# A change to a kernel

A Trainium2 kernel in raw Bass. Each change is traced through the code before it is run; then its result is given, and at the end why.

## The inputs

The reference program's inputs, by name, type and shape:

~~~text
x: float32 [64, 32, 512]
itok_B_0_7: int32 [64]
itok_B_2182_4065: int32 [64]
_lenS: int32 [64]
L0_cond_W_sess: float32 [8, 32, 64]
L0_cond_b_sess: float32 [8, 64]
L0_cond_W2: float32 [64, 32]
L0_cond_b2: float32 [32]
L0_ffn_A: float32 [4, 16, 512]
L0_ffn_B: float32 [4, 512, 16]
L0_ffn_Wr: float32 [4, 512]
L1_cond_W: float32 [512, 512]
L1_cond_Wr: float32 [8, 512]
L1_cond_A: float32 [8, 16, 512]
L1_cond_B: float32 [8, 512, 16]
L1_ffn_W_base: float32 [512, 512]
L1_ffn_b_base: float32 [512]
L1_ffn_enc0: float32 [32, 512]
L1_ffn_enc1: float32 [8, 512]
L1_ffn_coefs0: float32 [3, 512, 32]
L1_ffn_coefs1: float32 [3, 512, 8]
L1_ffn_mask0: bool [3, 512, 32]
L1_ffn_mask1: bool [3, 512, 8]
~~~

## The kernel

This version passes the check below. Parts that the changes do not touch are left out, as marked.

~~~python
from contextlib import ExitStack
import numpy as np
import concourse.bass as bass
from concourse import mybir
class Tile:
    def __init__(self, n, c, ring, total):
        self.n, self.c, self.ring, self.total = n, c, ring, total
        self.slot = c % ring
    def __add__(self, d):
        return Tile(self.n, self.c + d, self.ring, self.total)
    def __sub__(self, d):
        return self + (-d)
    @property
    def real(self):
        return self.n is not None or 0 <= self.c < self.total
    def count(self, per_tile=1, more=0):
        if self.n is None:
            return per_tile * self.c + more
        return self.n * (per_tile * self.ring) + (per_tile * self.c + more)
    def round(self, per_round, more=0):
        if self.n is None:
            return per_round * (self.c // self.ring) + more
        return self.n * per_round + (per_round * (self.c // self.ring) + more)
    def after(self, d):
        return self.n is not None or self.c >= d
def run_tiles(eng, ring, total, first, last, body, head=None):
    head = head or 2 * ring - 1
    rounds = (total - 2 - head) // ring
    stop = head + rounds * ring
    for c in range(first, head):
        body(Tile(None, c, ring, total))
    with eng.Fori(0, rounds) as n:
        for c in range(head, head + ring):
            body(Tile(n, c, ring, total))
    for c in range(stop, last + 1):
        body(Tile(None, c, ring, total))
def adaln_ffn(nc, x, session_ids, seq_lens, channel_counts, W_sess, b_sess, W2, b2, A0, B0, Wr0,
# ... lines 38 to 40 left out
    ALU = mybir.AluOpType
    ACT = mybir.ActivationFunctionType
    X = mybir.AxisListType.X
    ds = bass.ds
    NB, C, T = x.shape
    S, _, H = W_sess.shape
    P = 128
    QB = P // C
    NT = NB // QB
    NC = T // P
    E0, R = A0.shape[0], A0.shape[1]
    E1 = A1.shape[0]
    D = T
    K0, K1 = E0 * R, E1 * R
    NM = K0 + E0
    R0, R1 = enc0.shape[0], enc1.shape[0]
    RE = R0 + R1
    NE = coefs0.shape[0]
    L1C = K1 + E1
    NX = L1C + D
    HX = NX // 2
    OA = HX - L1C
    LANG_BIAS, SCALE0, SCALE1, NEG = 5.0, 4.0, 2.0, -3.0e38
    WARM_UP, KEEP_UP = 12, 6
    HP = P // 2
# ... lines 66 to 69 left out
    with ctx:
        def sb(name, shape, dt=fp32):
            return ctx.enter_context(nc.sbuf_tensor(name, shape, dt))
        def sem(name):
            return ctx.enter_context(nc.semaphore(name))
        bank = [ctx.enter_context(nc.psum_tensor(f"bank{k}", [P, 512], fp32)) for k in range(8)]
# ... lines 76 to 110 left out
        enc = sb("enc", [P, D])
        coef = sb("coef", [P, NE * NC, RE])
        mask = sb("mask", [P, NE * NC, RE], u8)
        wsum = sb("wsum", [P, NC, P])
        g_t = sb("g_t", [P, D])
        w_h, w_l = (select[:, k * NB:(k + 1) * NB, :].rearrange("p b c -> p (b c)").rearrange("p (k n) -> p k n", k=NC)
                    for k in range(2))
        wb_h = sb("wb_h", [P, NC, D], f32r)
# ... lines 119 to 121 left out
        b0_t = sb("b0_t", [P, E0 * NC, R])
        b0_h = sb("b0_h", [P, NC, 2, K0], f32r)
        b0_l = sb("b0_l", [P, NC, 2, K0], f32r)
        b1_h = sb("b1_h", [P, NC, K1], f32r)
        b1_l = sb("b1_l", [P, NC, K1], f32r)
        mxh = sb("mxh", [P, NC, NX], f32r)
        mxl = sb("mxl", [P, NC, NX], f32r)
        bmh = sb("bmh", [P, NX], f32r)
        bml = sb("bml", [P, NX], f32r)
        m2h = sb("m2h", [P, D], f32r)
        m2l = sb("m2l", [P, D], f32r)
        bias_b = sb("bias_b", [P, D])
        xn = sb("xn", [P, 2, 2, T])
        xg = [sb(f"xg{k}", [P, 2, T], f32r) for k in range(2)]
        wg_up = [sb(f"wg_up{k}", [P, 2, QB // 2, H], f32r) for k in range(2)]
        wg_low = [sb(f"wg_low{k}", [P, QB // 2, H], f32r) for k in range(2)]
        hact = sb("hact", [P, 2, 2, T])
        ysum = sb("ysum", [P, 2, NC, QB, C])
        y0 = sb("y0", [P, 2, NC, QB, C])
        mid = sb("mid", [P, NT, NM])
        r0 = [sb(f"r0_{k}", [P, NT, E0]) for k in range(7)]
        s0 = [sb(f"s0_{k}", [P, NT]) for k in range(8)]
        gates0 = sb("gates0", [P, NT, E0])
        lang = sb("lang", [P, NT, E1])
        xs = dft_sb
        xth = [sb(f"xth{k}", [P, NC, P], f32r) for k in range(3)]
        xtl = [sb(f"xtl{k}", [P, NC, P], f32r) for k in range(3)]
        gm = sb("gm", [P, 3, 2, K0])
        gmt = [sb(f"gmt{k}", [P, P], f32r) for k in range(3)]
        gh = sb("gh", [P, 3, K1])
        ght_h = [sb(f"ght_h{k}", [P, P], f32r) for k in range(3)]
        ght_l = [sb(f"ght_l{k}", [P, P], f32r) for k in range(3)]
        r1 = [sb(f"r1_{k}", [P, E1]) for k in range(8)]
        s1 = [sb(f"s1_{k}", [P, 1]) for k in range(9)]
        o_sb = wbase_nat
        ids_in, lens_in, sess_in, bsess_in, w2_in, b2_in = map(sem, ("ids_in", "lens_in", "sess_in", "bsess_in", "w2_in", "b2_in"))
        routers_in, coef_in, dft_in, enc_in = map(sem, ("routers_in", "coef_in", "dft_in", "enc_in"))
        wbase_in, w_in, a1_in, b1_in, b0_in, bias_in = map(sem, ("wbase_in", "w_in", "a1_in", "b1_in", "b0_in", "bias_in"))
# ... lines 160 to 167 left out
        routersT_saved, wsum_step = sem("routersT_saved"), sem("wsum_step")
        w_h_ready, w_split, b1_split = sem("w_h_ready"), sem("w_split"), sem("b1_split")
        b0_split = [sem(f"b0_split{k}") for k in range(2)]
        wbh_saved = sem("wbh_saved")
        x1_in = [sem(f"x1_in{k}") for k in range(2)]
        xh_ready, xl_ready, wb_ready = sem("xh_ready"), sem("xl_ready"), sem("wb_ready")
        a_done, h_ready = sem("a_done"), sem("h_ready")
        y_done, ysum_ready, y0_ready = sem("y_done"), sem("ysum_ready"), sem("y0_ready")
        mid_done, mid_saved = sem("mid_done"), sem("mid_saved")
        g_done, g_saved, wb_done, wb_saved = sem("g_done"), sem("g_saved"), sem("wb_done"), sem("wb_saved")
        a1t_done, a1h_ready, a1l_ready, wr1_split = sem("a1t_done"), sem("a1h_ready"), sem("a1l_ready"), sem("wr1_split")
        m1_done, mx_ready, mxh_ready, mxl_ready = sem("m1_done"), sem("mx_ready"), sem("mxh_ready"), sem("mxl_ready")
        m2_done, m2h_ready, m2l_ready = sem("m2_done"), sem("m2h_ready"), sem("m2l_ready")
# ... lines 181 to 186 left out
        gh_ready, ght_done, ghth_ready, ghtl_ready = sem("gh_ready"), sem("ght_done"), sem("ghth_ready"), sem("ghtl_ready")
        out_done, out_saved, half_saved, gate1 = sem("out_done"), sem("out_saved"), sem("half_saved"), sem("gate1")
        stored = [sem(f"stored{k}") for k in range(3)]
        bank_a, bank_y, bank_mid = bank[0:2], bank[2:4], bank[4]
        slots = [(bank[0], bank[1]), (bank[2], bank[3]), (bank[4], bank[5])]
        bank_g, bank_x = bank[6], bank[7]
        bank_bm = bank[5], bank[3]
        bank_wb = bank[4:8]
        bank_small, bank_g_t, bank_a1 = bank[2], bank[3], bank[5]
        psum_hbias = bank_small[:, 0:NB]
        psum_routers = bank_small[:, NB:NB + NC * (NM + E1)].rearrange("p (k n) -> p k n", k=NC)
        def select_part(engine, k):
            n = NB // 2
            return engine.tensor_tensor(
                select[:, k * n:(k + 1) * n, :],
                id_sel[:, :, :].rearrange("p j b -> p (j b)")[:, k * n:(k + 1) * n].unsqueeze(2).to_broadcast([P, n, C]),
                delta[:, :].unsqueeze(1).to_broadcast([P, n, C]), ALU.mult)
        block = ctx.enter_context(nc.Block())
        @block.sync
        def _(sp):
            def load(t):
                if not t.real:
                    return
                if t.after(2):
                    sp.wait_ge(xl_ready, t.count(2, -2))
                for half in range(2):
                    sp.dma_start(xn[half * HP:(half + 1) * HP, t.slot, :, :],
                                 x_groups[:, ds(t.count(), 1), :, :].squeeze(1)).then_inc(x1_in[t.slot], 16)
            def double_w(first, last, doubled):
                for j in range(2):
                    here, there = slice(j * HP, (j + 1) * HP), slice((1 - j) * HP, (2 - j) * HP)
                    sp.dma_start(w_up[there, first:last, j, :], w_up[here, first:last, j, :]).then_inc(doubled, 16)
            sp.dma_start(id_b[:, :], session_ids.partition_broadcast(P)).then_inc(ids_in, 16)
            sp.dma_start(cc_b[:, :], channel_counts.partition_broadcast(P)).then_inc(ids_in, 16)
            sp.dma_start(w_sess[:, :, :], W_sess.rearrange("(j s) c h -> (s c) j h", j=2)).then_inc(sess_in, 16)
            load(Tile(None, 0, 2, NT))
            sp.dma_start(b_sess2[:, :, :], b_sess.unsqueeze(1).to_broadcast([S, 2, H])).then_inc(bsess_in, 16)
            sp.dma_start(routers[0:K0, :], A0.rearrange("e r t -> (e r) t")).then_inc(routers_in, 16)
            sp.dma_start(routers[K0:NM, :], Wr0).then_inc(routers_in, 16)
# ... lines 226 to 228 left out
            sp.wait_ge(zeroed, 8 + QB)
            sp.dma_start(w2_blk[0:H, 0:C], W2).then_inc(w2_in, 16)
            sp.dma_start(w2_blk[H:2 * H, C:2 * C], W2).then_inc(w2_in, 16)
            sp.dma_start(enc[0:R0, :], enc0).then_inc(enc_in, 16)
            sp.dma_start(enc[R0:RE, :], enc1).then_inc(enc_in, 16)
            sp.wait_ge(wsel_saved, 3)
            double_w(0, 4, first_doubled)
            load(Tile(None, 1, 2, NT))
            sp.wait_ge(wsel_saved, 12)
            double_w(4, NT, rest_doubled)
            load(Tile(None, 2, 2, NT))
            load(Tile(None, 3, 2, NT))
            load(Tile(None, 4, 2, NT))
            sp.dma_start(a1_nat[:, :], A1.rearrange("e r d -> (e r) d")).then_inc(a1_in, 16)
            for k in range(2):
                sp.dma_start(w_nat[:, k * NC // 2:(k + 1) * NC // 2, :],
                             W.rearrange("(k p) n -> p k n", p=P)[:, k * NC // 2:(k + 1) * NC // 2, :]).then_inc(w_in, 16)
                load(Tile(None, 5 + k, 2, NT))
            sp.dma_start(b1_t[:, :, :], B1.rearrange("e (k p) r -> p (e k) r", p=P)).then_inc(b1_in, 16)
            load(Tile(None, 7, 2, NT))
            sp.dma_start(b0_t[:, :, :], B0.rearrange("e (k p) r -> p (e k) r", p=P)).then_inc(b0_in, 16)
            sp.dma_start(bias_b[:, :], b_base.partition_broadcast(P)).then_inc(bias_in, 16)
            run_tiles(sp, 2, NT, 8, NT - 1, load, head=8)
            sp.wait_ge(g_done, 1)
            def load2(t):
                if not t.real:
                    return
                if t.after(3):
                    sp.wait_ge(xt_done, t.count(1, -2))
                sp.dma_start(xs[:, t.slot, :], x_tiles[:, ds(t.count(), 1), :].squeeze(1)).then_inc(x2_in[t.slot], 16)
            def store(t):
                if not t.real:
                    return
                sp.wait_ge(half_saved, t.count(1, 1))
                if t.n is None and t.c == NT - 1:
                    sp.dma_start(out_tiles[:, t.c, 0:OA], o_sb[:, t.slot, 0:OA]).then_inc(stored[t.slot], 16)
                    sp.wait_ge(out_saved, NT)
                    sp.dma_start(out_tiles[:, t.c, OA:D], o_sb[:, t.slot, OA:D]).then_inc(stored[t.slot], 16)
                    return
                sp.wait_ge(out_saved, t.count(1, 1))
                sp.dma_start(out_tiles[:, ds(t.count(), 1), :].squeeze(1), o_sb[:, t.slot, :]).then_inc(stored[t.slot], 16)
            def step(t):
                load2(t + 2)
                store(t - 2)
# ... lines 273 to 276 left out
        def _(pool):
# ... lines 278 to 308 left out
            def spread_w(t):
                if not t.real:
                    return
                if t.after(2):
                    pool.wait_ge(a_done, t.count(2, -2))
                if t.n is None and t.c == 0:
                    pool.wait_ge(pair_ready, 1)
                    pool.wait_ge(wsel_saved, 3)
                    pool.wait_ge(first_doubled, 32)
                if t.n is None and t.c == 3:
                    pool.wait_ge(wsel_saved, 12)
                    pool.wait_ge(rest_doubled, 32)
                up = [P, 2, QB // 2, H]
                g.tensor_tensor(wg_up[t.slot][:, :, :, :], w_up[:, ds(t.count(), 1), :, :].squeeze(1).unsqueeze(2).to_broadcast(up),
                                pair[:, :].unsqueeze(1).unsqueeze(3).to_broadcast(up), ALU.mult).then_inc(wb_ready, 1)
                low = [P, QB // 2, H]
                g.tensor_tensor(wg_low[t.slot][:, :, :], w_low[:, ds(t.count(), 1), :].to_broadcast(low),
                                pair[:, :].unsqueeze(2).to_broadcast(low), ALU.mult).then_inc(wb_ready, 1)
            def mask_y(t):
                if not t.real:
                    return
                pool.wait_ge(ysum_ready, t.count(1, 1))
                if t.after(2):
                    pool.wait_ge(mid_done, t.count(1, -1))
                g.tensor_tensor(y0[:, t.slot, :, :, :], ysum[:, t.slot, :, :, :],
                                t_mask[:, :, ds(t.count(QB), QB)].unsqueeze(3).to_broadcast([P, NC, QB, C]),
                                ALU.mult).then_inc(y0_ready, 1)
            def step(t):
                spread_w(t + 1)
                mask_y(t - 1)
            run_tiles(pool, 2, NT, -1, NT + 1, step)
            def gate_l0(t):
                if not t.real:
                    return
                if t.after(3):
                    pool.wait_ge(gmt_done, t.count(1, -2))
                shape = [P, 2, E0, R]
                g.tensor_tensor(gm[:, t.slot, :, :].rearrange("p a (e r) -> p a e r", e=E0),
                                mid[:, ds(t.count(), 1), 0:K0].rearrange("p a (e r) -> p a e r", e=E0).to_broadcast(shape),
                                gates0[:, ds(t.count(), 1), :].unsqueeze(3).to_broadcast(shape),
                                ALU.mult).then_inc(gm_ready, 1)
# ... lines 350 to 352 left out
        def _(act):
            a = nc.scalar
            act.wait_ge(consts, 5)
            a.activation(table[:, 0:1], p_col[:, :], ACT.Gelu).then_inc(table_used, 1)
            act.dma_start(wbase_nat[:, :, :], W_base.rearrange("(k p) n -> p k n", p=P)).then_inc(wbase_in, 16)
            for dst, src in ((coef, (coefs0, coefs1)), (mask, (mask0, mask1))):
                act.dma_start(dst[:, :, 0:R0], src[0].rearrange("e (k p) r -> p (e k) r", p=P)).then_inc(coef_in, 16)
                act.dma_start(dst[:, :, R0:RE], src[1].rearrange("e (k p) r -> p (e k) r", p=P)).then_inc(coef_in, 16)
            act.dma_start(dft_sb[:, :, :], dft.rearrange("(k p) n -> p k n", p=P)).then_inc(dft_in, 16)
            def split_x(t):
                act.wait_ge(x1_in[t.slot], t.round(32, 32))
                a.activation(xg[t.slot][:, :, :], xn[:, t.slot, :, :], ACT.Copy).then_inc(xh_ready, 1)
            def gelu(t):
                if (t + 2).real and not t.real:
                    split_x(t + 2)
                if not t.real:
                    return
                for j in range(2):
                    act.wait_ge(a_done, t.count(2, j + 1))
                    if t.after(2) and j == 0:
                        act.wait_ge(y_done, t.count(1, -1))
                    a.activation(hact[:, t.slot, j, :], bank_a[j][:, :], ACT.Gelu,
                                 bias=h_bias[:, ds(t.count(2, j), 1)]).then_inc(h_ready, 1)
                if (t + 2).real:
                    split_x(t + 2)
            def save_wsel(k):
                act.wait_ge(wsel_done, k + 1)
                four = slice(k * 4, (k + 1) * 4)
                gathered = bank[k][:, :].rearrange("p (g a h) -> p g a h", g=4, a=2)
                for j in range(2):
                    half = slice(j * HP, (j + 1) * HP)
                    a.activation(w_up[half, four, j, :], gathered[half, :, 0, :], ACT.Copy).then_inc(wsel_saved, 1)
                a.activation(w_low[:, four, :], gathered[:, :, 1, :], ACT.Copy).then_inc(wsel_saved, 1)
            split_x(Tile(None, 0, 2, NT))
            save_wsel(0)
            save_wsel(1)
            save_wsel(2)
            save_wsel(3)
            split_x(Tile(None, 1, 2, NT))
            act.wait_ge(small_done, 1)
            for k in range(2):
                a.activation(h_bias[k * H:(k + 1) * H, :], psum_hbias[k * H:(k + 1) * H, k:NB:2],
                             ACT.Copy).then_inc(hbias_saved, 1)
            act.wait_ge(hbias_saved, 2)
            act.wait_ge(g_done, 1)
            a.activation(g_t[:, :], bank_g_t[:, :], ACT.Copy).then_inc(g_saved, 1)
            gelu(Tile(None, 0, 2, NT))
            for m in range(NC):
                act.wait_ge(wb_done, m + 1)
                a.activation(wb_h[:, m, :], bank_wb[m][:, :], ACT.Copy).then_inc(wbh_saved, 1)
            gelu(Tile(None, 1, 2, NT))
            def gelu_and_w(t):
                gelu(t)
                if t.n is None and t.c >= NT - 2:
                    act.wait_ge(w_in, 32)
                    for k in range(2 * (t.c - NT + 2), 2 * (t.c - NT + 3)):
                        a.activation(w_h[:, k, :], w_nat[:, k, :], ACT.Copy).then_inc(w_h_ready, 1)
            run_tiles(act, 2, NT, 2, NT - 1, gelu_and_w)
            a.activation(table[:, 1:2], p_col[:, :], ACT.Sigmoid).then_inc(table_used, 1)
            act.wait_ge(a1t_done, 1)
            a.activation(mxh[:, :, 0:K1], bank_a1[:, :].rearrange("p (k n) -> p k n", k=NC), ACT.Copy).then_inc(a1h_ready, 1)
# ... lines 414 to 421 left out
            def step(t):
                u = t + 1
                if u.real:
                    act.wait_ge(xt_done, u.count(1, 1))
                    if u.after(3):
                        act.wait_ge(x_done, u.count(1, -2))
                    a.activation(xth[u.slot][:, :, :], bank_x[:, :].rearrange("p (k n) -> p k n", k=NC),
                                 ACT.Copy).then_inc(xth_ready, 1)
                u = t + 1
                if u.real:
                    act.wait_ge(gmt_done, u.count(1, 1))
                    a.activation(gmt[u.slot][:, :], bank_g[:, P:2 * P], ACT.Copy).then_inc(gmth_ready, 1)
                u = t - 1
                if u.real:
                    act.wait_ge(gap1_ready, u.count(1, 1))
                    a.activation(s1[5][:, :], s1[2][:, :], ACT.Sigmoid, scale=-1.0).then_inc(exp1_ready, 1)
                    a.activation(s1[6][:, :], s1[2][:, :], ACT.Sigmoid).then_inc(exp1_ready, 1)
                u = t - 1
                if u.real:
                    act.wait_ge(ght_done, u.count(1, 1))
                    if u.after(3):
                        act.wait_ge(out_done, u.count(2, -4))
                    a.activation(ght_h[u.slot][:, :], bank_g[:, 0:P], ACT.Copy).then_inc(ghth_ready, 1)
# ... lines 445 to 450 left out
        def _(dve):
# ... lines 452 to 482 left out
            def step(t):
                u = t + 1
                if u.real:
                    dve.wait_ge(xh_ready, u.count(1, 1))
                    for j in range(2):
                        low = slice((1 - j) * HP, (2 - j) * HP)
                        v.tensor_tensor(xg[u.slot][low, j, :], xn[low, u.slot, j, :], xg[u.slot][low, j, :].bitcast(fp32),
                                        ALU.subtract).then_inc(xl_ready, 1)
                u = t - 1
                if u.real:
                    dve.wait_ge(y_done, u.count(1, 1))
                    if u.after(2):
                        dve.wait_ge(y0_ready, u.count(1, -1))
                    v.tensor_tensor(ysum[:, u.slot, :, :, :].rearrange("p k b c -> p (k b) c"),
                                    bank_y[u.slot][:, :].rearrange("p (n c) -> p n c", c=C),
                                    b2_b[:, :].unsqueeze(1).to_broadcast([P, NC * QB, C]), ALU.add).then_inc(ysum_ready, 1)
                u = t - 2
                if u.real:
                    dve.wait_ge(mid_done, u.count(1, 1))
                    v.tensor_copy(mid[:, ds(u.count(), 1), :].squeeze(1), bank_mid[:, 0:NM]).then_inc(mid_saved, 1)
            step(Tile(None, -1, 2, NT))
            dve.wait_ge(coef_in, 64)
            v.tensor_tensor(coef[:, :, :], coef[:, :, :], mask[:, :, :], ALU.mult).then_inc(wsum_step, 1)
            dve.wait_ge(wsum_step, 1)
            dve.wait_ge(zeroed, 8 + QB)
            v.tensor_tensor(wsum[:, :, 0:RE], coef[:, 0:NC, :], coef[:, NC:2 * NC, :], ALU.add).then_inc(wsum_step, 1)
            for e in range(2, NE):
                dve.wait_ge(wsum_step, e)
                v.tensor_tensor(wsum[:, :, 0:RE], wsum[:, :, 0:RE], coef[:, e * NC:(e + 1) * NC, :], ALU.add).then_inc(wsum_step, 1)
            step(Tile(None, 0, 2, NT))
            dve.wait_ge(hbias_saved, 2)
            v.tensor_copy(routersT[:, :, :], psum_routers).then_inc(routersT_saved, 1)
            dve.wait_ge(lens_in, 16)
            for k in range(NC):
                v.tensor_scalar(t_mask[:, k, :], sl_b[:, :], t_col[:, k:k + 1], None, ALU.is_gt).then_inc(prep, 1)
            dve.wait_ge(b2_in, 16)
            step(Tile(None, 1, 2, NT))
            def wb_low(m):
                dve.wait_ge(wbh_saved, m + 1)
                v.tensor_tensor(wb_l[:, m, :], bank_wb[m][:, :], wb_h[:, m, :].bitcast(fp32), ALU.subtract).then_inc(wb_saved, 1)
            wb_low(0)
            def split_scaled(parts, src, scale, s):
                src = src[:, :, :].rearrange("p (e k) r -> p k e r", k=NC)
                high, low = (part.rearrange("p k (e r) -> p k e r", r=R) for part in parts)
                v.tensor_scalar(high, src, scale, None, ALU.mult).then_inc(s, 1)
                dve.wait_ge(s, 1)
                for k in range(NC):
                    v.scalar_tensor_tensor(low[:, k], src[:, k], scale, high[:, k].bitcast(fp32), ALU.mult,
                                           ALU.subtract).then_inc(s, 1)
            def step_and_weights(t):
                step(t)
                if t.n is None and 2 <= t.c < NC + 1:
                    wb_low(t.c - 1)
                if t.n is None and t.c in (NT - 2, NT - 1):
                    for k in range(2 * (t.c - NT + 2), 2 * (t.c - NT + 3)):
                        dve.wait_ge(w_h_ready, k + 1)
                        v.tensor_tensor(w_l[:, k, :], w_nat[:, k, :], w_h[:, k, :].bitcast(fp32), ALU.subtract).then_inc(w_split, 1)
                if t.n is None and t.c == NT - 3:
                    dve.wait_ge(b1_in, 16)
                    split_scaled((b1_h[:, :, :], b1_l[:, :, :]), b1_t, SCALE1, b1_split)
                if t.n is None and t.c == NT:
                    dve.wait_ge(b0_in, 16)
                    for k in range(2):
                        split_scaled((b0_h[:, :, k, :], b0_l[:, :, k, :]), b0_t, SCALE0, b0_split[k])
            run_tiles(dve, 2, NT, 2, NT + 1, step_and_weights, head=NC + 1)
            done = [0]
            def then(ins, s):
                done[0] += 1
                ins.then_inc(s, 1)
                dve.wait_ge(s, done[0])
# ... lines 553 to 556 left out
            def over(s):
                return s[:, :].unsqueeze(2).to_broadcast(wide)
            def first_max(values, top, eq, ranked, best, hot):
                then(v.tensor_reduce(top[:, :], values, X, ALU.max), route0)
                then(v.tensor_tensor(eq[:, :, :], values, over(top), ALU.is_equal), route0)
                then(v.tensor_tensor(ranked[:, :, :], eq[:, :, :], rev, ALU.mult), route0)
                then(v.tensor_reduce(best[:, :], ranked[:, :, :], X, ALU.max), route0)
                then(v.tensor_tensor(hot[:, :, :], ranked[:, :, :], over(best), ALU.is_equal), route0)
# ... lines 565 to 569 left out
            then(v.tensor_tensor(r0[5][:, :, :], r0[2][:, :, :], over(s0[5]), ALU.mult), route0)
            then(v.tensor_tensor(r0[6][:, :, :], r0[4][:, :, :], over(s0[6]), ALU.mult), route0)
            v.tensor_tensor(gates0[:, :, :], r0[5][:, :, :], r0[6][:, :, :], ALU.add).then_inc(gates0_ready, 1)
            v.tensor_copy(mxh[:, :, K1:L1C], routersT[:, :, NM:NM + E1]).then_inc(wr1_split, 1)
            dve.wait_ge(wr1_split, 1)
            v.tensor_tensor(mxl[:, :, K1:L1C], routersT[:, :, NM:NM + E1], mxh[:, :, K1:L1C].bitcast(fp32),
                            ALU.subtract).then_inc(wr1_split, 1)
# ... lines 577 to 601 left out
            def chained(u, steps):
                if u.real:
                    dve.wait_ge(route1, u.count(ROUTE1, steps))
            def output(u, h):
                if u.real:
                    dve.wait_ge(out_done, u.count(2, h + 1))
                    if u.after(3) and h == 0:
                        dve.wait_ge(stored[u.slot], u.round(16))
                    cols, src = ((slice(0, OA), slots[u.slot][0][:, L1C:HX]), (slice(OA, D), slots[u.slot][1][:, 0:HX]))[h]
                    v.tensor_tensor(o_sb[:, u.slot, cols], src, bias_b[:, cols], ALU.add).then_inc((half_saved, out_saved)[h], 1)
# ... lines 612 to 687 left out
        def _(pe):
            mm = nc.tensor.matmul
            def gather(first, last):
                for t in range(first, last):
                    for j in range(2):
                        done = mm(bank[t // 4][:, (t % 4) * 2 * H:(t % 4 + 1) * 2 * H],
                                  select[:, j * NB + t * QB:j * NB + (t + 1) * QB, :].rearrange("p b c -> p (b c)"),
                                  w_sess2[:, j, :, :].rearrange("p a h -> p (a h)"), start=(j == 0), stop=(j == 1))
                    if t % 4 == 3:
                        done.then_inc(wsel_done, 1)
# ... lines 698 to 717 left out
                last = nc.tensor.transpose(psum_routers[:, k, :], routers[:, k * P:(k + 1) * P], ident[0:n, 0:n])
            last.then_inc(small_done, 1)
            pe.wait_ge(dft_in, 16)
            pe.wait_ge(wsum_step, NE)
            pe.wait_ge(wsel_saved, 12)
            for k in range(NC):
                last = mm(bank_g_t[:, :], wsum[:, k, :], dft_sb[:, k, :], start=(k == 0), stop=(k == NC - 1))
            last.then_inc(g_done, 1)
            def step(t):
                u = t
                if u.real:
                    pe.wait_ge(xl_ready, u.count(2, 2))
                    pe.wait_ge(wb_ready, u.count(2, 2))
                    for j in range(2):
                        up = slice(j * HP, (j + 1) * HP)
                        if u.after(1):
                            pe.wait_ge(h_ready, u.count(2, j - 1))
                        else:
                            pe.wait_ge(wsel_saved, 3 * j + 3)
                        mm(bank_a[j][:, :], wg_up[u.slot][:, j, :, :].rearrange("p b h -> p (b h)"), xg[u.slot][:, j, :],
                           start=True, stop=False)
                        mm(bank_a[j][:, :], wg_low[u.slot][up, :, :].rearrange("p b h -> p (b h)"), xg[u.slot][up, j, :],
                           start=False, stop=True).then_inc(a_done, 1)
                u = t - 1
                if u.real:
                    if u.after(2):
                        pe.wait_ge(ysum_ready, u.count(1, -1))
                    elif u.c == 0:
                        pe.wait_ge(w2_in, 32)
                        pe.wait_ge(routersT_saved, 1)
                    else:
                        pe.wait_ge(g_saved, 1)
                    for j in range(2):
                        pe.wait_ge(h_ready, u.count(2, j + 1))
                        for k in range(NC):
                            last = mm(bank_y[u.slot][:, k * P + j * 2 * C:k * P + (j + 1) * 2 * C],
                                      hact[:, u.slot, j, k * P:(k + 1) * P], w2_blk[:, :], start=True, stop=True)
                    last.then_inc(y_done, 1)
                u = t - 2
                if u.real:
                    pe.wait_ge(y0_ready, u.count(1, 1))
                    if u.after(1):
                        pe.wait_ge(mid_saved, u.count())
                    if u.n is None and u.c == 0:
                        pe.wait_ge(wb_saved, 1)
                    for k in range(NC):
                        last = mm(bank_mid[:, 0:NM], y0[:, u.slot, k, :, :].rearrange("p b c -> p (b c)"),
                                  routersT[:, k, 0:NM], start=(k == 0), stop=(k == NC - 1))
                    last.then_inc(mid_done, 1)
            step(Tile(None, 0, 2, NT))
            pe.wait_ge(enc_in, 32)
            pe.wait_ge(g_saved, 1)
            for m in range(NC):
                mm(bank_wb[m][:, :], enc[:, m * P:(m + 1) * P], g_t[:, :], start=False, stop=True).then_inc(wb_done, 1)
            step(Tile(None, 1, 2, NT))
            run_tiles(pe, 2, NT, 2, NT, step)
            pe.wait_ge(a1_in, 16)
            pe.wait_ge(wb_saved, NC)
            for k in range(NC):
                last = nc.tensor.transpose(bank_a1[:, k * P:(k + 1) * P], a1_nat[:, k * P:(k + 1) * P], ident[:, :])
            last.then_inc(a1t_done, 1)
            def split_product(dst, lhs, rhs, cols, ready=None):
                parts = [(lhs[0], rhs[0]), (lhs[0], rhs[1]), (lhs[1], rhs[0])]
                for k in range(NC):
                    if ready is not None:
                        pe.wait_ge(ready, k + 1)
                    for part, (a, b) in enumerate(parts):
                        last = mm(dst, a(k), b[:, k, cols], start=(k == 0 and part == 0), stop=(k == NC - 1 and part == 2))
                return last
            def product_m1(d):
                at = slice(d * P, (d + 1) * P)
                split_product(bank[d][:, :], [lambda k, w=w: w[:, k, at] for w in (w_h, w_l)], (wb_h, wb_l),
                              slice(0, D), w_split).then_inc(m1_done, 1)
            product_m1(0)
            step(Tile(None, NT + 1, 2, NT))
            for d in range(1, NC):
                product_m1(d)
            pe.wait_ge(b1_split, 1 + NC)
# ... lines 796 to 872 left out
_INS = ["x", "itok_B_0_7", "itok_B_2182_4065", "_lenS", "L0_cond_W_sess", "L0_cond_b_sess", "L0_cond_W2", "L0_cond_b2",
        "L0_ffn_A", "L0_ffn_B", "L0_ffn_Wr", "L1_cond_W", "L1_cond_Wr", "L1_cond_A", "L1_cond_B", "L1_ffn_W_base",
        "L1_ffn_b_base", "L1_ffn_enc0", "L1_ffn_enc1", "L1_ffn_coefs0", "L1_ffn_coefs1", "L1_ffn_mask0", "L1_ffn_mask1"]
def half_irfft(n):
    t = np.arange(n)
    rows = [np.full(n, 1.0 / np.sqrt(n))]
    for m in range(1, (n - 1) // 2 + 1):
        angle = 2.0 * np.pi * ((m * t) % n) / n
        rows += [np.sqrt(2.0 / n) * np.cos(angle), np.sqrt(2.0 / n) * np.sin(angle)]
    if n % 2 == 0:
        rows.append(np.where(t % 2 == 0, 1.0, -1.0) / np.sqrt(n))
    return (0.5 * np.stack(rows)).astype(np.float32)
def kernel(**inputs):
# ... lines 886 to 893 left out
    args = [nc.dram_tensor(n, a.shape, mybir.dt.from_np(a.dtype), kind="ExternalInput").ap() for n, a in arrays.items()]
    out = nc.dram_tensor("out_0", arrays["in_x"].shape, mybir.dt.float32, kind="ExternalOutput").ap()
# ... lines 896 to 899 left out
~~~

## The check

Each version is built for the chip and then run in the instruction-level simulator with its race detector on. The run must end, and the outputs must be finite and agree with the reference within bounds. A version can fail by a data race, a semaphore race, a deadlock, NaN or inf, wrong values, a read of memory that it has not written, or a refusal by the build. The simulator fills memory that was never written with NaN and refuses most reads of bytes that still belong to an earlier tile.

## Change 1, to the kernel above

~~~diff
--- before.py
+++ after.py
@@ -112,7 +112,6 @@
         coef = sb("coef", [P, NE * NC, RE])
         mask = sb("mask", [P, NE * NC, RE], u8)
         wsum = sb("wsum", [P, NC, P])
-        g_t = sb("g_t", [P, D])
         w_h, w_l = (select[:, k * NB:(k + 1) * NB, :].rearrange("p b c -> p (b c)").rearrange("p (k n) -> p k n", k=NC)
                     for k in range(2))
         wb_h = sb("wb_h", [P, NC, D], f32r)
@@ -126,31 +125,30 @@
         b1_l = sb("b1_l", [P, NC, K1], f32r)
         mxh = sb("mxh", [P, NC, NX], f32r)
         mxl = sb("mxl", [P, NC, NX], f32r)
+        enc_up, enc_low, g_parts = (mxl[:, k, 0:D] for k in range(3))
         bmh = sb("bmh", [P, NX], f32r)
         bml = sb("bml", [P, NX], f32r)
         m2h = sb("m2h", [P, D], f32r)
         m2l = sb("m2l", [P, D], f32r)
         bias_b = sb("bias_b", [P, D])
-        xn = sb("xn", [P, 2, 2, T])
-        xg = [sb(f"xg{k}", [P, 2, T], f32r) for k in range(2)]
-        wg_up = [sb(f"wg_up{k}", [P, 2, QB // 2, H], f32r) for k in range(2)]
-        wg_low = [sb(f"wg_low{k}", [P, QB // 2, H], f32r) for k in range(2)]
-        hact = sb("hact", [P, 2, 2, T])
-        ysum = sb("ysum", [P, 2, NC, QB, C])
-        y0 = sb("y0", [P, 2, NC, QB, C])
+        xn = sb("xn", [P, 3, 2, T])
+        xg = [sb(f"xg{k}", [P, 2, T], f32r) for k in range(3)]
+        wg_up = [sb(f"wg_up{k}", [P, 2, QB // 2, H], f32r) for k in range(3)]
+        wg_low = [sb(f"wg_low{k}", [P, QB // 2, H], f32r) for k in range(3)]
+        hact = sb("hact", [P, 3, 2, T])
+        ysum = sb("ysum", [P, 3, NC, QB, C])
+        y0 = sb("y0", [P, 3, NC, QB, C])
         mid = sb("mid", [P, NT, NM])
         r0 = [sb(f"r0_{k}", [P, NT, E0]) for k in range(7)]
         s0 = [sb(f"s0_{k}", [P, NT]) for k in range(8)]
         gates0 = sb("gates0", [P, NT, E0])
         lang = sb("lang", [P, NT, E1])
         xs = dft_sb
-        xth = [sb(f"xth{k}", [P, NC, P], f32r) for k in range(3)]
-        xtl = [sb(f"xtl{k}", [P, NC, P], f32r) for k in range(3)]
+        xth, xtl = ([buf[:, part, :].rearrange("p (k n) -> p k n", k=NC) for buf in xg] for part in range(2))
         gm = sb("gm", [P, 3, 2, K0])
-        gmt = [sb(f"gmt{k}", [P, P], f32r) for k in range(3)]
+        gmt = [buf[:, :, :].rearrange("p b h -> p (b h)") for buf in wg_low]
         gh = sb("gh", [P, 3, K1])
-        ght_h = [sb(f"ght_h{k}", [P, P], f32r) for k in range(3)]
-        ght_l = [sb(f"ght_l{k}", [P, P], f32r) for k in range(3)]
+        ght_h, ght_l = ([buf[:, part, :, :].rearrange("p b h -> p (b h)") for buf in wg_up] for part in range(2))
         r1 = [sb(f"r1_{k}", [P, E1]) for k in range(8)]
         s1 = [sb(f"s1_{k}", [P, 1]) for k in range(9)]
         o_sb = wbase_nat
@@ -169,12 +167,13 @@
         w_h_ready, w_split, b1_split = sem("w_h_ready"), sem("w_split"), sem("b1_split")
         b0_split = [sem(f"b0_split{k}") for k in range(2)]
         wbh_saved = sem("wbh_saved")
-        x1_in = [sem(f"x1_in{k}") for k in range(2)]
+        x1_in = [sem(f"x1_in{k}") for k in range(3)]
         xh_ready, xl_ready, wb_ready = sem("xh_ready"), sem("xl_ready"), sem("wb_ready")
         a_done, h_ready = sem("a_done"), sem("h_ready")
         y_done, ysum_ready, y0_ready = sem("y_done"), sem("ysum_ready"), sem("y0_ready")
         mid_done, mid_saved = sem("mid_done"), sem("mid_saved")
-        g_done, g_saved, wb_done, wb_saved = sem("g_done"), sem("g_saved"), sem("wb_done"), sem("wb_saved")
+        g_done, g_up_saved, g_low_saved, wb_done, wb_saved = map(sem, ("g_done", "g_up_saved", "g_low_saved", "wb_done", "wb_saved"))
+        enc_up_ready, enc_low_ready = sem("enc_up_ready"), sem("enc_low_ready")
         a1t_done, a1h_ready, a1l_ready, wr1_split = sem("a1t_done"), sem("a1h_ready"), sem("a1l_ready"), sem("wr1_split")
         m1_done, mx_ready, mxh_ready, mxl_ready = sem("m1_done"), sem("mx_ready"), sem("mxh_ready"), sem("mxl_ready")
         m2_done, m2h_ready, m2l_ready = sem("m2_done"), sem("m2h_ready"), sem("m2l_ready")
@@ -187,7 +186,7 @@
         gh_ready, ght_done, ghth_ready, ghtl_ready = sem("gh_ready"), sem("ght_done"), sem("ghth_ready"), sem("ghtl_ready")
         out_done, out_saved, half_saved, gate1 = sem("out_done"), sem("out_saved"), sem("half_saved"), sem("gate1")
         stored = [sem(f"stored{k}") for k in range(3)]
-        bank_a, bank_y, bank_mid = bank[0:2], bank[2:4], bank[4]
+        bank_a, bank_y, bank_mid = bank[0:2], (bank[2], bank[3], bank[5]), bank[4]
         slots = [(bank[0], bank[1]), (bank[2], bank[3]), (bank[4], bank[5])]
         bank_g, bank_x = bank[6], bank[7]
         bank_bm = bank[5], bank[3]
@@ -207,8 +206,8 @@
             def load(t):
                 if not t.real:
                     return
-                if t.after(2):
-                    sp.wait_ge(xl_ready, t.count(2, -2))
+                if t.after(3):
+                    sp.wait_ge(xl_ready, t.count(2, -4))
                 for half in range(2):
                     sp.dma_start(xn[half * HP:(half + 1) * HP, t.slot, :, :],
                                  x_groups[:, ds(t.count(), 1), :, :].squeeze(1)).then_inc(x1_in[t.slot], 16)
@@ -219,7 +218,6 @@
             sp.dma_start(id_b[:, :], session_ids.partition_broadcast(P)).then_inc(ids_in, 16)
             sp.dma_start(cc_b[:, :], channel_counts.partition_broadcast(P)).then_inc(ids_in, 16)
             sp.dma_start(w_sess[:, :, :], W_sess.rearrange("(j s) c h -> (s c) j h", j=2)).then_inc(sess_in, 16)
-            load(Tile(None, 0, 2, NT))
             sp.dma_start(b_sess2[:, :, :], b_sess.unsqueeze(1).to_broadcast([S, 2, H])).then_inc(bsess_in, 16)
             sp.dma_start(routers[0:K0, :], A0.rearrange("e r t -> (e r) t")).then_inc(routers_in, 16)
             sp.dma_start(routers[K0:NM, :], Wr0).then_inc(routers_in, 16)
@@ -229,26 +227,28 @@
             sp.wait_ge(zeroed, 8 + QB)
             sp.dma_start(w2_blk[0:H, 0:C], W2).then_inc(w2_in, 16)
             sp.dma_start(w2_blk[H:2 * H, C:2 * C], W2).then_inc(w2_in, 16)
-            sp.dma_start(enc[0:R0, :], enc0).then_inc(enc_in, 16)
-            sp.dma_start(enc[R0:RE, :], enc1).then_inc(enc_in, 16)
+            for half in range(2):
+                sp.dma_start(enc[half * HP:half * HP + R0, :], enc0).then_inc(enc_in, 16)
+                sp.dma_start(enc[half * HP + R0:half * HP + RE, :], enc1).then_inc(enc_in, 16)
+            load(Tile(None, 0, 3, NT))
             sp.wait_ge(wsel_saved, 3)
             double_w(0, 4, first_doubled)
-            load(Tile(None, 1, 2, NT))
+            load(Tile(None, 1, 3, NT))
             sp.wait_ge(wsel_saved, 12)
             double_w(4, NT, rest_doubled)
-            load(Tile(None, 2, 2, NT))
-            load(Tile(None, 3, 2, NT))
-            load(Tile(None, 4, 2, NT))
+            load(Tile(None, 2, 3, NT))
+            load(Tile(None, 3, 3, NT))
+            load(Tile(None, 4, 3, NT))
             sp.dma_start(a1_nat[:, :], A1.rearrange("e r d -> (e r) d")).then_inc(a1_in, 16)
             for k in range(2):
                 sp.dma_start(w_nat[:, k * NC // 2:(k + 1) * NC // 2, :],
                              W.rearrange("(k p) n -> p k n", p=P)[:, k * NC // 2:(k + 1) * NC // 2, :]).then_inc(w_in, 16)
-                load(Tile(None, 5 + k, 2, NT))
+                load(Tile(None, 5 + k, 3, NT))
             sp.dma_start(b1_t[:, :, :], B1.rearrange("e (k p) r -> p (e k) r", p=P)).then_inc(b1_in, 16)
-            load(Tile(None, 7, 2, NT))
+            load(Tile(None, 7, 3, NT))
             sp.dma_start(b0_t[:, :, :], B0.rearrange("e (k p) r -> p (e k) r", p=P)).then_inc(b0_in, 16)
             sp.dma_start(bias_b[:, :], b_base.partition_broadcast(P)).then_inc(bias_in, 16)
-            run_tiles(sp, 2, NT, 8, NT - 1, load, head=8)
+            run_tiles(sp, 3, NT, 8, NT - 1, load, head=8)
             sp.wait_ge(g_done, 1)
             def load2(t):
                 if not t.real:
@@ -309,13 +309,13 @@
             def spread_w(t):
                 if not t.real:
                     return
-                if t.after(2):
-                    pool.wait_ge(a_done, t.count(2, -2))
+                if t.after(3):
+                    pool.wait_ge(a_done, t.count(2, -4))
                 if t.n is None and t.c == 0:
                     pool.wait_ge(pair_ready, 1)
                     pool.wait_ge(wsel_saved, 3)
                     pool.wait_ge(first_doubled, 32)
-                if t.n is None and t.c == 3:
+                if t.n is None and t.c == 4:
                     pool.wait_ge(wsel_saved, 12)
                     pool.wait_ge(rest_doubled, 32)
                 up = [P, 2, QB // 2, H]
@@ -328,15 +328,15 @@
                 if not t.real:
                     return
                 pool.wait_ge(ysum_ready, t.count(1, 1))
-                if t.after(2):
-                    pool.wait_ge(mid_done, t.count(1, -1))
+                if t.after(3):
+                    pool.wait_ge(mid_done, t.count(1, -2))
                 g.tensor_tensor(y0[:, t.slot, :, :, :], ysum[:, t.slot, :, :, :],
                                 t_mask[:, :, ds(t.count(QB), QB)].unsqueeze(3).to_broadcast([P, NC, QB, C]),
                                 ALU.mult).then_inc(y0_ready, 1)
             def step(t):
                 spread_w(t + 1)
                 mask_y(t - 1)
-            run_tiles(pool, 2, NT, -1, NT + 1, step)
+            run_tiles(pool, 3, NT, -1, NT + 1, step)
             def gate_l0(t):
                 if not t.real:
                     return
@@ -354,6 +354,7 @@
             a = nc.scalar
             act.wait_ge(consts, 5)
             a.activation(table[:, 0:1], p_col[:, :], ACT.Gelu).then_inc(table_used, 1)
+            act.wait_ge(ids_in, 32)
             act.dma_start(wbase_nat[:, :, :], W_base.rearrange("(k p) n -> p k n", p=P)).then_inc(wbase_in, 16)
             for dst, src in ((coef, (coefs0, coefs1)), (mask, (mask0, mask1))):
                 act.dma_start(dst[:, :, 0:R0], src[0].rearrange("e (k p) r -> p (e k) r", p=P)).then_inc(coef_in, 16)
@@ -369,8 +370,8 @@
                     return
                 for j in range(2):
                     act.wait_ge(a_done, t.count(2, j + 1))
-                    if t.after(2) and j == 0:
-                        act.wait_ge(y_done, t.count(1, -1))
+                    if t.after(3) and j == 0:
+                        act.wait_ge(y_done, t.count(1, -2))
                     a.activation(hact[:, t.slot, j, :], bank_a[j][:, :], ACT.Gelu,
                                  bias=h_bias[:, ds(t.count(2, j), 1)]).then_inc(h_ready, 1)
                 if (t + 2).real:
@@ -383,31 +384,33 @@
                     half = slice(j * HP, (j + 1) * HP)
                     a.activation(w_up[half, four, j, :], gathered[half, :, 0, :], ACT.Copy).then_inc(wsel_saved, 1)
                 a.activation(w_low[:, four, :], gathered[:, :, 1, :], ACT.Copy).then_inc(wsel_saved, 1)
-            split_x(Tile(None, 0, 2, NT))
             save_wsel(0)
             save_wsel(1)
             save_wsel(2)
             save_wsel(3)
-            split_x(Tile(None, 1, 2, NT))
+            act.wait_ge(enc_in, 64)
+            a.activation(enc_up, enc[:, :], ACT.Copy).then_inc(enc_up_ready, 1)
             act.wait_ge(small_done, 1)
             for k in range(2):
                 a.activation(h_bias[k * H:(k + 1) * H, :], psum_hbias[k * H:(k + 1) * H, k:NB:2],
                              ACT.Copy).then_inc(hbias_saved, 1)
             act.wait_ge(hbias_saved, 2)
+            split_x(Tile(None, 0, 3, NT))
             act.wait_ge(g_done, 1)
-            a.activation(g_t[:, :], bank_g_t[:, :], ACT.Copy).then_inc(g_saved, 1)
-            gelu(Tile(None, 0, 2, NT))
+            a.activation(g_parts, bank_g_t[:, :], ACT.Copy).then_inc(g_up_saved, 1)
+            split_x(Tile(None, 1, 3, NT))
+            gelu(Tile(None, 0, 3, NT))
             for m in range(NC):
                 act.wait_ge(wb_done, m + 1)
                 a.activation(wb_h[:, m, :], bank_wb[m][:, :], ACT.Copy).then_inc(wbh_saved, 1)
-            gelu(Tile(None, 1, 2, NT))
+            gelu(Tile(None, 1, 3, NT))
             def gelu_and_w(t):
                 gelu(t)
                 if t.n is None and t.c >= NT - 2:
                     act.wait_ge(w_in, 32)
                     for k in range(2 * (t.c - NT + 2), 2 * (t.c - NT + 3)):
                         a.activation(w_h[:, k, :], w_nat[:, k, :], ACT.Copy).then_inc(w_h_ready, 1)
-            run_tiles(act, 2, NT, 2, NT - 1, gelu_and_w)
+            run_tiles(act, 3, NT, 2, NT - 1, gelu_and_w)
             a.activation(table[:, 1:2], p_col[:, :], ACT.Sigmoid).then_inc(table_used, 1)
             act.wait_ge(a1t_done, 1)
             a.activation(mxh[:, :, 0:K1], bank_a1[:, :].rearrange("p (k n) -> p k n", k=NC), ACT.Copy).then_inc(a1h_ready, 1)
@@ -491,8 +494,8 @@
                 u = t - 1
                 if u.real:
                     dve.wait_ge(y_done, u.count(1, 1))
-                    if u.after(2):
-                        dve.wait_ge(y0_ready, u.count(1, -1))
+                    if u.after(3):
+                        dve.wait_ge(y0_ready, u.count(1, -2))
                     v.tensor_tensor(ysum[:, u.slot, :, :, :].rearrange("p k b c -> p (k b) c"),
                                     bank_y[u.slot][:, :].rearrange("p (n c) -> p n c", c=C),
                                     b2_b[:, :].unsqueeze(1).to_broadcast([P, NC * QB, C]), ALU.add).then_inc(ysum_ready, 1)
@@ -500,7 +503,6 @@
                 if u.real:
                     dve.wait_ge(mid_done, u.count(1, 1))
                     v.tensor_copy(mid[:, ds(u.count(), 1), :].squeeze(1), bank_mid[:, 0:NM]).then_inc(mid_saved, 1)
-            step(Tile(None, -1, 2, NT))
             dve.wait_ge(coef_in, 64)
             v.tensor_tensor(coef[:, :, :], coef[:, :, :], mask[:, :, :], ALU.mult).then_inc(wsum_step, 1)
             dve.wait_ge(wsum_step, 1)
@@ -509,18 +511,26 @@
             for e in range(2, NE):
                 dve.wait_ge(wsum_step, e)
                 v.tensor_tensor(wsum[:, :, 0:RE], wsum[:, :, 0:RE], coef[:, e * NC:(e + 1) * NC, :], ALU.add).then_inc(wsum_step, 1)
-            step(Tile(None, 0, 2, NT))
+            dve.wait_ge(wsum_step, NE)
+            v.tensor_copy(wsum[:, :, HP:HP + RE], wsum[:, :, 0:RE]).then_inc(wsum_step, 1)
+            dve.wait_ge(enc_up_ready, 1)
+            v.tensor_tensor(enc_low[0:HP, :], enc[0:HP, :], enc_up[0:HP, :].bitcast(fp32), ALU.subtract).then_inc(enc_low_ready, 1)
             dve.wait_ge(hbias_saved, 2)
             v.tensor_copy(routersT[:, :, :], psum_routers).then_inc(routersT_saved, 1)
             dve.wait_ge(lens_in, 16)
             for k in range(NC):
                 v.tensor_scalar(t_mask[:, k, :], sl_b[:, :], t_col[:, k:k + 1], None, ALU.is_gt).then_inc(prep, 1)
             dve.wait_ge(b2_in, 16)
-            step(Tile(None, 1, 2, NT))
+            step(Tile(None, -1, 3, NT))
+            dve.wait_ge(g_up_saved, 1)
+            v.tensor_tensor(g_parts[HP:P, :], bank_g_t[HP:P, :], g_parts[HP:P, :].bitcast(fp32), ALU.subtract).then_inc(g_low_saved, 1)
+            step(Tile(None, 0, 3, NT))
+            step(Tile(None, 1, 3, NT))
             def wb_low(m):
                 dve.wait_ge(wbh_saved, m + 1)
                 v.tensor_tensor(wb_l[:, m, :], bank_wb[m][:, :], wb_h[:, m, :].bitcast(fp32), ALU.subtract).then_inc(wb_saved, 1)
             wb_low(0)
+            wb_low(1)
             def split_scaled(parts, src, scale, s):
                 src = src[:, :, :].rearrange("p (e k) r -> p k e r", k=NC)
                 high, low = (part.rearrange("p k (e r) -> p k e r", r=R) for part in parts)
@@ -531,20 +541,16 @@
                                            ALU.subtract).then_inc(s, 1)
             def step_and_weights(t):
                 step(t)
-                if t.n is None and 2 <= t.c < NC + 1:
-                    wb_low(t.c - 1)
+                if t.n is None and 2 <= t.c < NC:
+                    wb_low(t.c)
                 if t.n is None and t.c in (NT - 2, NT - 1):
                     for k in range(2 * (t.c - NT + 2), 2 * (t.c - NT + 3)):
                         dve.wait_ge(w_h_ready, k + 1)
                         v.tensor_tensor(w_l[:, k, :], w_nat[:, k, :], w_h[:, k, :].bitcast(fp32), ALU.subtract).then_inc(w_split, 1)
-                if t.n is None and t.c == NT - 3:
+                if t.n is None and t.c == NT:
                     dve.wait_ge(b1_in, 16)
                     split_scaled((b1_h[:, :, :], b1_l[:, :, :]), b1_t, SCALE1, b1_split)
-                if t.n is None and t.c == NT:
-                    dve.wait_ge(b0_in, 16)
-                    for k in range(2):
-                        split_scaled((b0_h[:, :, k, :], b0_l[:, :, k, :]), b0_t, SCALE0, b0_split[k])
-            run_tiles(dve, 2, NT, 2, NT + 1, step_and_weights, head=NC + 1)
+            run_tiles(dve, 3, NT, 2, NT + 1, step_and_weights)
             done = [0]
             def then(ins, s):
                 done[0] += 1
@@ -570,6 +576,9 @@
             then(v.tensor_tensor(r0[5][:, :, :], r0[2][:, :, :], over(s0[5]), ALU.mult), route0)
             then(v.tensor_tensor(r0[6][:, :, :], r0[4][:, :, :], over(s0[6]), ALU.mult), route0)
             v.tensor_tensor(gates0[:, :, :], r0[5][:, :, :], r0[6][:, :, :], ALU.add).then_inc(gates0_ready, 1)
+            dve.wait_ge(b0_in, 16)
+            for k in range(2):
+                split_scaled((b0_h[:, :, k, :], b0_l[:, :, k, :]), b0_t, SCALE0, b0_split[k])
             v.tensor_copy(mxh[:, :, K1:L1C], routersT[:, :, NM:NM + E1]).then_inc(wr1_split, 1)
             dve.wait_ge(wr1_split, 1)
             v.tensor_tensor(mxl[:, :, K1:L1C], routersT[:, :, NM:NM + E1], mxh[:, :, K1:L1C].bitcast(fp32),
@@ -718,7 +727,7 @@
                 last = nc.tensor.transpose(psum_routers[:, k, :], routers[:, k * P:(k + 1) * P], ident[0:n, 0:n])
             last.then_inc(small_done, 1)
             pe.wait_ge(dft_in, 16)
-            pe.wait_ge(wsum_step, NE)
+            pe.wait_ge(wsum_step, NE + 1)
             pe.wait_ge(wsel_saved, 12)
             for k in range(NC):
                 last = mm(bank_g_t[:, :], wsum[:, k, :], dft_sb[:, k, :], start=(k == 0), stop=(k == NC - 1))
@@ -740,13 +749,13 @@
                            start=False, stop=True).then_inc(a_done, 1)
                 u = t - 1
                 if u.real:
-                    if u.after(2):
-                        pe.wait_ge(ysum_ready, u.count(1, -1))
+                    if u.after(3):
+                        pe.wait_ge(ysum_ready, u.count(1, -2))
                     elif u.c == 0:
                         pe.wait_ge(w2_in, 32)
                         pe.wait_ge(routersT_saved, 1)
                     else:
-                        pe.wait_ge(g_saved, 1)
+                        pe.wait_ge(*((g_low_saved, 1), (wb_saved, 2))[u.c - 1])
                     for j in range(2):
                         pe.wait_ge(h_ready, u.count(2, j + 1))
                         for k in range(NC):
@@ -764,13 +773,16 @@
                         last = mm(bank_mid[:, 0:NM], y0[:, u.slot, k, :, :].rearrange("p b c -> p (b c)"),
                                   routersT[:, k, 0:NM], start=(k == 0), stop=(k == NC - 1))
                     last.then_inc(mid_done, 1)
-            step(Tile(None, 0, 2, NT))
-            pe.wait_ge(enc_in, 32)
-            pe.wait_ge(g_saved, 1)
+            step(Tile(None, 0, 3, NT))
+            pe.wait_ge(enc_up_ready, 1)
+            pe.wait_ge(enc_low_ready, 1)
+            pe.wait_ge(g_low_saved, 1)
             for m in range(NC):
-                mm(bank_wb[m][:, :], enc[:, m * P:(m + 1) * P], g_t[:, :], start=False, stop=True).then_inc(wb_done, 1)
-            step(Tile(None, 1, 2, NT))
-            run_tiles(pe, 2, NT, 2, NT, step)
+                at = slice(m * P, (m + 1) * P)
+                mm(bank_wb[m][:, :], enc_up[:, at], g_parts, start=False, stop=False)
+                mm(bank_wb[m][:, :], enc_low[0:HP, at], g_parts[0:HP, :], start=False, stop=True).then_inc(wb_done, 1)
+            step(Tile(None, 1, 3, NT))
+            run_tiles(pe, 3, NT, 2, NT, step)
             pe.wait_ge(a1_in, 16)
             pe.wait_ge(wb_saved, NC)
             for k in range(NC):
@@ -789,7 +801,7 @@
                 split_product(bank[d][:, :], [lambda k, w=w: w[:, k, at] for w in (w_h, w_l)], (wb_h, wb_l),
                               slice(0, D), w_split).then_inc(m1_done, 1)
             product_m1(0)
-            step(Tile(None, NT + 1, 2, NT))
+            step(Tile(None, NT + 1, 3, NT))
             for d in range(1, NC):
                 product_m1(d)
             pe.wait_ge(b1_split, 1 + NC)
~~~

### Trace

1. The hunks in order.
- `g_t` is dropped. `enc_up, enc_low, g_parts` become views of `mxl[:, 0..2, 0:D]`.
- `xn, xg, wg_up, wg_low, hact, ysum, y0` go from two slots to three. `xth/xtl` become views of `xg`, `gmt` of `wg_low`, and `ght_h/ght_l` of `wg_up`.
- `x1_in` gets three semaphores. `g_saved` becomes `g_up_saved` and `g_low_saved`; `enc_up_ready` and `enc_low_ready` are new.
- `bank_y` gains bank 5.
- sp: loads take ring 3, `enc` is loaded twice (`enc_in` to 64), and load 0 moves later.
- pool: slot waits use a distance of three; the rest_doubled wait moves to tile 4.
- act: an `ids_in` wait, `enc_up`, `g_parts`, and moved split_x calls.
- dve: wsum copy, `enc_low`, low half of `g_parts`, wb_low one tile earlier, b1 and b0 splits later.
- pe: `wsum_step` NE+1, new bank_y waits, two matmuls per wb bank.

2. Sizes. `save_wsel` covers 4 groups of 4 tiles, so NT = 16. Four 2C-wide halves fitting P give C = 32, QB = 4, H = 64. With NC = 4, T = D = 512. `wg_low` flattens to 2*64 = 128 columns, which is gmt's old width; each `wg_up` part is 128 too. `xg[:, part, :]` is 512 = NC*P. All views fit, and the f32r dtype is unchanged. Per partition, 2 + 12 + 1.5 + 3 = 18.5 KiB leaves and 4+4+1+0.5+4+2+2 = 17.5 KiB arrives, so space shrinks.

3. `run_tiles` with ring 3: head 5, rounds (16-2-5)//3 = 3, stop 14. Static 2..4, loop 5..13, tail from 14. In the loop, `t+2` reaches 15 and `t-2` starts at 3, all real. The sp run with head 8 has 2 rounds and stop 14. `wb_low(t.c)` at c = 2, 3 is static; `NT-2`, `NT-1`, `NT` are in the tail. Pool's `t.c == 4` comes from t = 3, also static, and tiles 0..3 need only the first four groups doubled. No static branch falls into the loop.

4. Are the slot waits right?
- xn: load(3) waits `xl_ready` 2, so tile 0 was read by DVE, and by ACT before `xh_ready`.
- xg: split_x(t+2) follows `a_done` 2t+2, so tile t-1, the old owner, is finished.
- wg: spread_w(3) waits `a_done` 2, tile 0.
- hact: tile 3 waits `y_done` 1. ysum waits `y0_ready` 1, and y0 waits `mid_done` 1.
- A middle trip, n = 1, c = 6: tile 9, slot 0; `count(1,-2)` = 7, so tiles 0..6 are done, and tile 6 is the old owner.
- x1_in: tile 9 waits 32*3+32 = 128, the fourth load of that slot. The next load on it waits for that tile's `xl_ready`, so the semaphore cannot run ahead.

5. Is bank 5 free when y(2) uses it? It is also `bank_wb[1]`. `pe.wait_ge(*((g_low_saved, 1), (wb_saved, 2))[u.c - 1])` gives `wb_saved` 2 for u.c = 2, and DVE runs `wb_low(0)` then `wb_low(1)`, the latter after ACT's read through `wbh_saved`. For u.c = 1, bank 3 waits `g_low_saved`, after both the ACT and the DVE read of `bank_g_t`. For u = 3, `ysum_ready` 1 frees bank 2.

6. Bank 5 again at the end: `bank_a1` is also bank 5, and its transposes wait only `a1_in` and `wb_saved`. The last user is tile 14 (slot 2). Could DVE still be reading it? At t = 16 PE does mid for tile 14 and waits `y0_ready` 15. Pool's mask_y(14) waited `ysum_ready` 15, so DVE's read has ended. Tile 15 is in bank 2, and product_m1(2) comes after `step(Tile(None, NT + 1, 3, NT))`, which waits `y0_ready` 16. Product 0 writes bank 0 after `h_ready` 32 from y(15).

7. Startup, is there a cycle? SP issues all four enc DMAs and load 0 after `zeroed`, before waiting for `wsel_saved`. ACT does save_wsel, `enc_in` 64, `enc_up`, biases, split_x(0), g_done. DVE does wsum, `enc_up_ready`, `hbias_saved`, then step(-1) with `xh_ready` 1. PE's g matmuls wait `wsum_step` NE+1: one mask product, NE-1 adds and the copy make NE+1. ACT writes `g_parts`, then split_x(1), then gelu(0), which needs only PE step(0). PE's wb matmuls need `g_low_saved`, which DVE gives after step(-1).

8. DVE step(1) waits `xh_ready` 3, from gelu(0), and then `y_done` 1. PE step(1) needs `xl_ready` 4, given by DVE step(0). Its y(0) needs `routersT_saved`, already given. PE step(2) needs `xl_ready` 6, signalled in DVE step(1) before that step's y wait. Its mid(0) needs `wb_saved` 1, given after step(1). PE step(3) needs `wb_saved` 2. Each wait points backwards, so no cycle appears. The added `ids_in` 32 depends on two SP DMAs that need nothing from ACT.

9. Arithmetic of the wb correction. wsum columns 64..64+RE repeat 0..RE, so g appears in both halves. `g_parts` is rounded g, then rows 64..127 become `bank_g_t - g_parts`. `enc_up @ g_parts` gives high*high plus high*low; `enc_low[0:HP]` with `g_parts[0:HP]` gives low*high. That is the same three-part split as `split_product`. Only the last of the two matmuls signals `wb_done`, and both use `start=False`. Per the Trainium skill's PSUM page such a matmul adds where the bit is set; the preload's lines are left out, but the first matmul keeps the old one's flag and target.

10. Unwritten bytes: the old matmul read all rows of `enc` and of `wsum`, with waits on `zeroed` before both are filled. The extra rows 64.. lie in that range. The zeroing lines themselves are left out. `enc_low` is read only in rows 0:64, the rows DVE writes. The subtraction's two SBUF inputs start at partition 0; the `g_parts` one has one PSUM and one SBUF input, both at 64, within the Trainium skill's VectorE and PSUM operand limits. Its in-place output matches its input's addresses.

11. Reuse of `mxl`: printed DVE writes to it follow `wb_low(3)`, which follows `wbh_saved` 4 and ACT's `wb_done` 4. PE's reads of enc_up, enc_low and g_parts have finished. The mxl[:, :, 0:K1] writer is left out.

12. Reuse of xg, wg_low, wg_up in the second pass: ACT's xth, gmt and ght_h writes come after gelu(15), which waited `a_done` 32, so every first-pass matmul has read them. The writers of xtl and ght_l are left out; their semaphores `xth_ready` and `ghth_ready` come from ACT after that point.

13. Delayed splits: b1 at t = 16 only waits a DMA that SP issued early; PE needs it after products 0..3, and step(17) needs ysum(15), which DVE does before the split. The b0 split after `gates0_ready` also waits only a DMA. PE's b0 wait is left out.

14. Riskiest is bank 5 shared by wb, y and a1; `wb_saved` 2 closes its start and `y0_ready` 15 its end. No fault appears in the printed lines. The remaining doubt is in left-out writers of the aliased buffers. The forecast is a pass.

Verdict before the run: it passes the check (chance of passing: 82 in 100).

### Result

The version passed the check.

## Why change 1 passed

A near version deadlocked:

~~~text
DeadlockException: Deadlock detected!
simulate(): machine quiescent with 22 timeline(s) still parked — deadlock:
  core 0 I-1094: parked on SemWait { wait: SyncWait { sync_type: semaphore, id: 170, ant_name: Some("m2h_ready"), wait_mode: sem_ge_imm, wait_value: Some(1), wait_reg: None }, receive_overhead_ns: 7 }
  core 0 I-156: parked on SemWait { wait: SyncWait { sync_type: semaphore, id: 182, ant_name: Some("xt_done"), wait_mode: sem_ge_imm, wait_value: Some(1), wait_reg: None }, receive_overhead_ns: 0 }
[cut]
~~~

From that version to this one:

~~~diff
--- before.py
+++ after.py
@@ -548,11 +548,7 @@
                         dve.wait_ge(w_h_ready, k + 1)
                         v.tensor_tensor(w_l[:, k, :], w_nat[:, k, :], w_h[:, k, :].bitcast(fp32), ALU.subtract).then_inc(w_split, 1)
-                if t.n is None and t.c == NT - 3:
+                if t.n is None and t.c == NT:
                     dve.wait_ge(b1_in, 16)
                     split_scaled((b1_h[:, :, :], b1_l[:, :, :]), b1_t, SCALE1, b1_split)
-                if t.n is None and t.c == NT:
-                    dve.wait_ge(b0_in, 16)
-                    for k in range(2):
-                        split_scaled((b0_h[:, :, k, :], b0_l[:, :, k, :]), b0_t, SCALE0, b0_split[k])
             run_tiles(dve, 3, NT, 2, NT + 1, step_and_weights)
             done = [0]
@@ -581,4 +577,7 @@
             then(v.tensor_tensor(r0[6][:, :, :], r0[4][:, :, :], over(s0[6]), ALU.mult), route0)
             v.tensor_tensor(gates0[:, :, :], r0[5][:, :, :], r0[6][:, :, :], ALU.add).then_inc(gates0_ready, 1)
+            dve.wait_ge(b0_in, 16)
+            for k in range(2):
+                split_scaled((b0_h[:, :, k, :], b0_l[:, :, k, :]), b0_t, SCALE0, b0_split[k])
             v.tensor_copy(mxh[:, :, K1:L1C], routersT[:, :, NM:NM + E1]).then_inc(wr1_split, 1)
             dve.wait_ge(wr1_split, 1)
~~~

The near version broke at a one-off DVE task guarded by a fixed tile number. `run_tiles` passes `Tile(None, ...)` only outside its loop. The old call, ring 2 and `head=NC+1` = 5, with NT = 16, gave `rounds` = (16-2-5)//2 = 4 and `stop` = 13, so `t.c == NT - 3` was a static tail tile.

Ring 3 keeps head 5 by default but gives 3 rounds and `stop` = 14. The loop covers tiles 5 to 13, traced with c = 5, 6, 7 and `t.n` set. `t.n is None and t.c == NT - 3` is then never true.

In the near version the b1 split was therefore never emitted. `b1_split` got no increment, and `pe.wait_ge(b1_split, 1 + NC)` could not pass. The printed message shows waits on `m2h_ready` and `xt_done`. That these lie downstream of the PE wait is likely: the PE line is cut from the message and the code between is left out.

The passing version uses `t.c == NT`, tile 16, in the static tail 14 to 17. `split_scaled` then gives 1 + NC = 5 increments, what PE awaits. This rule comes from the code: `stop = head + rounds * ring` and `t.n is None`. DVE's step(16) adds ysum(15) before the split, so PE's step(17) is not held up by it.

On a chip. No chip run of this version is shown, and a pass in the simulator leaves that open.

The trace in hindsight. The forecast was right. Step 3 decided it: `stop` 14 puts every guarded tile outside the loop; step 13 placed the b1 split. The trace named bank 5 as riskiest rather than this guard.

Step 2, "Four 2C-wide halves fitting P", is false: two fit, 2 * 2C = 128; C = 32 stands.
Step 7, gelu(0) "needs only PE step(0)", is false: it also calls `split_x(t + 2)`, which waits `x1_in[2]` for 32.
Step 13, "only waits a DMA", is false for both splits: `split_scaled` also has `dve.wait_ge(s, 1)`, met by its own first instruction.

Steps 9 to 13 left points on omitted lines: the preload, zeroing, `mxl`, `xtl` and `ght_l` writers, PE's b0 wait. The pass settles them for the simulator only.

To carry over. When the ring of `run_tiles` changes, recompute `stop` and check that every body branch guarded by `t.n is None and t.c == ...` still lands in the static head or tail, since otherwise its semaphore increments are never emitted.
